# A change to a kernel

A Trainium2 kernel in raw Bass. Each change is traced through the code before it is run; then its result is given, and at the end why.

## The inputs

The reference program's inputs, by name, type and shape:

~~~text
x: float32 [1250, 512]
src: int32 [40000]
dst: int32 [40000]
L0_gnn_Wk: float32 [512, 256]
L0_gnn_bk: float32 [256]
L0_gnn_Wq: float32 [512, 256]
L0_gnn_bq: float32 [256]
L0_gnn_Wv: float32 [512, 256]
L0_gnn_bv: float32 [256]
L0_gnn_Wa: float32 [256, 512]
L0_gnn_ba: float32 [512]
L0_gnn_Wf: float32 [512, 512]
L0_gnn_bf: float32 [512]
L0_mix_Wq: float32 [512, 512]
L0_mix_bq: float32 [512]
L0_mix_Wk: float32 [512, 512]
L0_mix_bk: float32 [512]
L0_mix_Wv: float32 [512, 512]
L0_mix_bv: float32 [512]
L0_mix_Wo: float32 [512, 512]
L0_mix_bo: float32 [512]
L0_ffn_ln1_g: float32 [512]
L0_ffn_ln1_b: float32 [512]
L0_ffn_Wr: float32 [512, 64]
L0_ffn_codebook: float32 [64, 64]
L0_ffn_W1: float32 [64, 512, 256]
L0_ffn_b1: float32 [64, 256]
L0_ffn_W2: float32 [64, 256, 512]
L0_ffn_b2: float32 [64, 512]
L0_ffn_Ws1: float32 [512, 1024]
L0_ffn_bs1: float32 [1024]
L0_ffn_Ws2: float32 [1024, 512]
L0_ffn_bs2: float32 [512]
L0_ffn_ffln_g: float32 [512]
L0_ffn_ffln_b: float32 [512]
L0_ffn_Wf1: float32 [512, 256]
L0_ffn_bf1: float32 [256]
L0_ffn_Wf2: float32 [256, 512]
L0_ffn_bf2: float32 [512]
~~~

## The kernel

This version passes the check below. Parts that the changes do not touch are left out, as marked.

~~~python
from contextlib import ExitStack
import numpy as np
import concourse.bass as bass
from concourse import mybir
F32 = mybir.dt.float32
F32R = mybir.dt.float32r
BF16 = mybir.dt.bfloat16
F16 = mybir.dt.float16
I32 = mybir.dt.int32
U32 = mybir.dt.uint32
ALU = mybir.AluOpType
ACT = mybir.ActivationFunctionType
AX = mybir.AxisListType
N, D, P = 1250, 512, 125
T = N // P
KD = D // 128
# ... lines 17 to 20 left out
E, TOPK, DFF, DSH = 64, 2, 256, 1024
B = 128
RANKS = -(-N // B) * B
U = 4
# ... lines 25 to 27 left out
CHUNKS = [(0, 500), (500, 500), (1000, 250)]
# ... lines 29 to 32 left out
COLS = {}
for _name, _n in (("mbq", 4), ("gbq", 2), ("gbk", 2), ("ba", 4), ("bs1", 8), ("bf1", 2), ("g1", 4),
                  ("b1ln", 4), ("gf", 4), ("bfln", 4), ("eb1", 2 * E)):
    COLS[_name] = (sum(n for _, n in COLS.values()), _n)
NCOLS = sum(n for _, n in COLS.values())
ROWS = {"mbk": 0, "mbv": 1, "mbo": 2, "gbf": 3, "bs2": 4, "bf2": 5, "gbv": 6}
class Turns:
# ... lines 40 to 45 left out
    def bank(self, name, i):
        return self.place[name][i] % RING
    def filled(self, name, i):
        return self.place[name][i] + 1
    def read(self, g):
        return self.who[g], self.who[:g + 1].count(self.who[g])
    def group_read(self, name, i):
        return self.read(self.place[name][i])
TURNS = Turns([
# ... lines 55 to 57 left out
    ("mix_o", ["dve"] * 20),
    ("moT", ["act"] * 10),
    ("mix_wo", ["dve"] * 10),
    ("gnn_qk", ["act"] * 12),
# ... lines 62 to 76 stand in the diff
        eng.wait_ge(sem, value)
def block_kernel(nc, A, out):
    ctx = ExitStack()
    with ctx:
# ... lines 81 to 84 left out
        def sem(name):
            return ctx.enter_context(nc.semaphore(name))
# ... lines 87 to 92 left out
        ident = keep("ident", [128, 128], F32)
        cols = keep("cols", [128, NCOLS], F32)
        rows = keep("rows", [128, len(ROWS), D], F32)
        XR = keep("XR", [P, T, D], F32)
        st = keep("st", [P, T, 6], F32)
        mv = keep("mv", [P, T, 2], F32)
        mv2 = keep("mv2", [P, T, 2], F32)
        rs = keep("rs", [P, T], F32)
        eps = keep("eps", [P, 1], F32)
        Wr_s = keep("Wr_s", [128, KD, E], F32)
        cbT_s = keep("cbT_s", [E, E], F32)
        b2_s = keep("b2_s", [E, D], F32)
# ... lines 105 to 107 left out
        wtop = keep("wtop", [P, T, TOPK], F32)
# ... lines 109 to 164 left out
        tf = ph("tf", [P, 2, D], F32, 30)
        yz = ph("yz", [P, T, D], F32, 102)
        HM = ph("HM", [P, T, D], F32, 20)
        hT = ph("hT", [128, KD, N], F32, 60)
        Ws1_s = ph("Ws1_s", [128, KD, DSH], F32, 80)
        Ws2_s = ph("Ws2_s", [128, DSH // 128, D], F32, 0)
        hsT = ph("hsT", [128, 2, DSH // 128, 250], F32, 96)
        Wf1_s = ph("Wf1_s", [128, KD, DFF], F32, 16)
        Wf2_s = ph("Wf2_s", [128, 2, D], F32, 112)
# ... lines 174 to 180 left out
        combT = ph("combT", [E, N], F32, 54)
# ... lines 182 to 196 left out
        Yt = ph("Yt", [P, 2, TOPK, D], F32, 80)
        fz = ph("fz", [P, 2, D], F32, 88)
        fT = ph("fT", [128, KD, N], F32, 60)
        f1T = ph("f1T", [128, 2, N], F32, 96)
        outS = ph("outS", [P, 2, D], F32, 92)
        ps = ctx.enter_context(nc.psum_tensor("ps", [128, 8 * 512], F32))
        def bank(b, n, p=128, off=0):
            return ps[0:p, b * 512 + off:b * 512 + off + n]
# ... lines 205 to 217 left out
        ws1_in, ws2_in, wf1_in, wf2_in = sem("ws1_in"), sem("ws2_in"), sem("wf1_in"), sem("wf2_in")
        st_in = [sem(f"st_in{i}") for i in range(4)]
        w_in = [sem(f"w_in{u}") for u in range(U)]
        consts = sem("consts")
# ... lines 222 to 227 stand in the diff
        tk_made, ek_made, kf_made = sem("tk_made"), sem("ek_made"), sem("kf_made")
        kv_summed, kvb_made = sem("kv_summed"), sem("kvb_made")
        kv_used = sem("kv_used")
        split_made = sem("split_made")
# ... lines 232 to 244 left out
        y_made, z_made, z_out = sem("y_made"), sem("z_made"), sem("z_out")
# ... lines 246 to 253 left out
        yt_in = [sem(f"yt_in{i}") for i in range(2)]
        yt_used, fz_made = sem("yt_used"), sem("fz_made")
# ... lines 256 to 258 left out
        def col(name, i, n=1, p=128):
            o = COLS[name][0] + i
            return cols[0:p, o:o + n]
        def row(name, n=D):
            return rows[0:P, ROWS[name], 0:n]
        def in_range(group):
            return nc.s_assert_within(group, 0, EC // EG - 1, skip_runtime_bounds_check_because=
                                      "first group + count is at most the number of groups, as made on VectorE")
        @blk.sync
        def _(sp):
# ... lines 269 to 272 left out
            for j, w in enumerate(("mWqT", "mWkT", "mWvT")):
# ... lines 274 to 277 left out
            for j, w in enumerate(("gWq", "gWk", "gWv")):
# ... lines 279 to 281 left out
            sp.dma_start(b2_s[:, :], A["b2"]).then_inc(small_in, 16)
# ... lines 283 to 288 left out
            sp.wait_ge(filled, TURNS.filled("mix_o", 19))
            for j, w in enumerate(("src", "dst")):
# ... lines 291 to 303 left out
            sp.wait_ge(filled, TURNS.filled("gnn_f", 9))
            sp.dma_start(Ws2_s[:, :, :], A["Ws2"].rearrange("(k p) n -> p k n", p=128)).then_inc(ws2_in, 16)
            sp.dma_start(Wf1_s[:, :, :], A["Wf1"].rearrange("(p k) n -> p k n", k=KD)).then_inc(wf1_in, 16)
            sp.dma_start(Ws1_s[:, :, :], A["Ws1"].rearrange("(p k) n -> p k n", k=KD)).then_inc(ws1_in, 16)
# ... lines 308 to 319 left out
            sp.dma_start(Wf2_s[:, :, :], A["Wf2"].rearrange("(p k) n -> p k n", k=2)).then_inc(wf2_in, 16)
# ... lines 321 to 323 left out
            for t in range(T):
                if t >= 2:
                    sp.wait_ge(yt_used, t - 1)
                sp.dma_start(Yt[:, t % 2], y_v[t]).then_inc(yt_in[t % 2], 16)
# ... lines 328 to 334 left out
        def _(gp):
            nc.gpsimd.memset(ident[:, :], 0.0)
            nc.gpsimd.memset(eps[:, :], 1e-5)
# ... lines 338 to 340 left out
            nc.gpsimd.affine_select(out=ident[:, :], in_=ident[:, :], compare_op=ALU.not_equal, fill=1.0,
# ... lines 342 to 344 left out
            for t in range(T):
                gp.wait_ge(xn_made, t + 1)
                nc.gpsimd.tensor_tensor(XR[:, t, :], xs[:, t, :], xn[:, t, :], ALU.add)
            gp.drain()
            for t in range(T):
                nc.gpsimd.tensor_tensor(XR[:, t, :], XR[:, t, :], row("mbo"), ALU.add)
            gp.drain().then_inc(xr_made, 1)
            gp.wait_ge(act_read, TURNS.group_read("xnT", 8)[1])
            gp.wait_ge(dve_read, TURNS.group_read("xnT", 9)[1])
            nc.gpsimd.memset(vt[:, :, :, 128:129], 1.0)
            gp.drain().then_inc(consts, 1)
            gp.wait_ge(filled, TURNS.filled("mix_o", 19))
# ... lines 357 to 379 left out
            for b, (lo_b, n_b) in enumerate(at_range):
# ... lines 381 to 386 left out
            for i in range(4):
                gp.wait_ge(qk_out[i], 32)
            nc.gpsimd.memset(C[:, :, N:NQ], 0.0)
# ... lines 390 to 406 stand in the diff
            nc.gpsimd.memset(ones[:, :], 1.0)
            gp.drain()
            nc.gpsimd.tensor_copy(iotaE[:, :], iotaE_i[:, :])
            nc.gpsimd.affine_select(out=ltri[:, :], in_=ones[:, :], compare_op=ALU.is_gt, fill=0.0,
# ... lines 411 to 416 stand in the diff
                for t in range(T):
                    gp.indirect_dma_start(
                        out=list_d, out_offset=bass.IndirectOffsetOnAxis(ap=posi[:, k, t:t + 1], axis=0),
                        in_=toki[:, k, t:t + 1], in_offset=None).then_inc(list_made, 16)
            gp.wait_ge(list_made, 16 * TOPK * T)
            gp.wait_ge(dve_read, TURNS.group_read("rank", 2)[1])
# ... lines 423 to 426 left out
            def wait_alone(s, value, j=0):
                gp.wait_ge(s, value)
                nc.gpsimd.tensor_tensor(carry[:, j, :], eps[0:1, :], eps[0:1, :], ALU.add)
# ... lines 430 to 485 left out
        def _(v):
            V_ = nc.vector
            def reads(name, i):
                v.wait_ge(filled, TURNS.filled(name, i))
            def stats(src, mvt, tiles):
                for t in tiles:
                    V_.bn_stats(st[:, t, :], src[:, t, :])
                v.drain()
                for t in tiles:
                    V_.bn_aggr(mvt[:, t, :], st[:, t, :])
                v.drain().then_inc(ln_var, 1)
            def inverse_std(count):
                v.wait_ge(ln_std, count)
                V_.reciprocal(rs[:, :], rs[:, :])
                v.drain()
            def normalise(dst, src, mvt, t):
                return V_.tensor_scalar(dst, src, mvt[:, t, 0:1], rs[:, t:t + 1], ALU.subtract, ALU.mult)
# ... lines 503 to 507 left out
            for t in range(T):
                normalise(xn[:, t, :], xs[:, t, :], mv, t).then_inc(xn_made, 1)
            for t in range(1, T, 2):
                reads("xnT", t)
                V_.tensor_copy(xnT[:, :, t * P:t * P + P],
                               bank(TURNS.bank("xnT", t), 4 * P).rearrange("p (k n) -> p k n", k=4)).then_inc(dve_read, 1)
            for m in range(KD):
                for c, (o, n) in enumerate(CHUNKS):
                    i = 3 * m + c
                    v.wait_ge(feat_q, i + 1)
                    V_.scalar_tensor_tensor(qT[:, m, o:o + n], eq[:, i % 2, 0:n], 1.0, rq[:, i % 2, 0:n],
                                            ALU.min, ALU.add).then_inc(qT_made, 1)
# ... lines 520 to 522 left out
            for t in range(T):
                reads("mix_kv", 2 * t)
                V_.tensor_tensor(tk[:, t % 2, :], bank(TURNS.bank("mix_kv", 2 * t), D, P), row("mbk"), ALU.add).then_inc(dve_read, 1)
# ... lines 526 to 530 left out
                V_.tensor_tensor(vt[:, t % 2, :, 0:128], bank(TURNS.bank("mix_kv", 2 * t + 1), D, P).rearrange("p (k n) -> p k n", k=KD),
                                 row("mbv").rearrange("p (k n) -> p k n", k=KD), ALU.add).then_inc(dve_read, 1)
# ... lines 533 to 539 left out
            for p in range(KD):
                src = ps[:, (6 + p // 2) * 512 + (p % 2) * 129:(6 + p // 2) * 512 + (p % 2) * 129 + 129]
# ... lines 542 to 546 left out
            v.wait_ge(xr_made, 1)
            for t in range(T):
# ... lines 549 to 557 left out
                for i in range(2):
                    V_.tensor_tensor(mo[:, t, 256 * i:256 * i + 256].rearrange("p (k h d) -> p k h d", k=2, h=2),
                                     pairs[i][:, :, 0:128].rearrange("p k (h d) -> p k h d", h=2),
                                     zt[:, t % 2, 4 * i:4 * i + 4].rearrange("p (k h) -> p k h", k=2).unsqueeze(3).to_broadcast([P, 2, 2, 64]),
                                     ALU.mult).then_inc(dve_read, 1)
            for t in range(T):
                reads("mix_wo", t)
                V_.tensor_tensor(XR[:, t, :], bank(TURNS.bank("mix_wo", t), D, P), XR[:, t, :], ALU.add).then_inc(dve_read, 1)
# ... lines 566 to 570 left out
            for i in range(4):
                v.wait_ge(act_read, TURNS.group_read("gnn_qk", 3 * i + 2)[1])
# ... lines 573 to 579 left out
            for t in range(T):
                reads("gnn_v", t)
                V_.tensor_tensor(V[:, t, :, 0:3:2, :], bank(TURNS.bank("gnn_v", t), HEADS * DK, P).rearrange("p (h j d) -> p h j d", j=2, d=DK),
                                 row("gbv", HEADS * DK).rearrange("p (h j d) -> p h j d", j=2, d=DK), ALU.add).then_inc(dve_read, 1)
# ... lines 584 to 589 left out
            V_.tensor_tensor(ov[:, 2, :], ov[:, 0, :], ov[:, 1, :], ALU.mult)
            v.drain()
            V_.tensor_tensor(ov[:, 0, :], ov[:, 2, :], gi[:, 0, :], ALU.mult)
            V_.tensor_tensor(ov[:, 1, :], ov[:, 2, :], gi[:, 1, :], ALU.mult)
# ... lines 594 to 598 left out
            V_.tensor_scalar(lo, lo, -1.0, float(EC // EG), ALU.mult, ALU.add)
            v.drain()
            V_.tensor_scalar(lim[:, 4:5], hi, -1.0, None, ALU.add)
# ... lines 602 to 610 left out
            for b, (lo_b, n_b) in enumerate(at_range):
# ... lines 612 to 619 left out
            def keep_heads(i, step):
                if step == 0:
                    v.wait_ge(den_kept, i + 1)
                if step < 4:
                    a, o = step // 2, (step % 2) * (PIECE // 2)
                    V_.reciprocal(rden[:, a, o:o + PIECE // 2], rden[:, a, o:o + PIECE // 2])
# ... lines 626 to 631 left out
                V_.scalar_tensor_tensor(aggT[32 * (h % 4):32 * (h % 4) + 32, h // 4, o:o + HALF].rearrange("p (a n) -> p a n", a=2),
                                        sums_of(i, 96 * j, 32), 0.0, rden[32 * j + 32:32 * j + 64, :, :], ALU.max, ALU.mult)
                if step == 5:
                    v.drain().then_inc(head_kept, 1)
            for n in range(HEADS * 2 * T):
# ... lines 637 to 639 left out
                    v.wait_ge(att_used, n // 2 - 1)
                o = (i % 2) * HALF
                V_.tensor_tensor(att[:, n % 4, :, :], scores_of(n), C[:, s, o:o + HALF].rearrange("p (a n) -> p a n", a=2), ALU.mult).then_inc(att_made, 1)
                if n % 2 and i >= 1 and 1 <= s <= 6:
# ... lines 644 to 665 stand in the diff
                V_.tensor_scalar(prob[:, 5 * i:5 * i + 5, :], bank(TURNS.bank("logit", i), 5 * E, P).rearrange("p (t e) -> p t e", t=5),
                                 1 / 0.7, None, ALU.mult).then_inc(dve_read, 1)
            v.drain()
            V_.tensor_reduce(sm[:, 0, :], prob[:, :, :], axis=AX.X, op=ALU.max)
            v.drain()
            V_.tensor_scalar(sm[:, 0, :], sm[:, 0, :], -1.0, None, ALU.mult)
            v.drain().then_inc(lmax_made, 1)
            v.wait_ge(prob_exp, T)
            V_.reciprocal(sm[:, 1, :], sm[:, 1, :])
            v.drain()
            V_.tensor_tensor(prob[:, :, :], prob[:, :, :], sm[:, 1, :].unsqueeze(2).to_broadcast([P, T, E]), ALU.mult)
# ... lines 677 to 682 left out
            V_.tensor_tensor(sm[:, 2, :].unsqueeze(2), top8[:, :, 0:1], top8[:, :, 1:2], ALU.add)
            v.drain()
            V_.reciprocal(sm[:, 2, :], sm[:, 2, :])
# ... lines 686 to 688 left out
            V_.tensor_tensor(wtop[:, :, :], top8[:, :, 0:TOPK], sm[:, 2, :].unsqueeze(2).to_broadcast([P, T, TOPK]), ALU.mult)
# ... lines 690 to 693 left out
            V_.tensor_tensor(Mb[:, :, :], M1[:, :, :], M2[:, :, :], ALU.add)
            v.drain().then_inc(m_made, 1)
            V_.tensor_tensor(prob[:, :, :], M1[:, :, :], wtop[:, :, 0:1].to_broadcast([P, T, E]), ALU.mult)
            V_.tensor_tensor(tmpr[:, :, :], M2[:, :, :], wtop[:, :, 1:2].to_broadcast([P, T, E]), ALU.mult)
            v.drain()
            V_.tensor_tensor(prob[:, :, :], prob[:, :, :], tmpr[:, :, :], ALU.add)
            v.drain()
            V_.tensor_scalar(prob[:, :, :], prob[:, :, :], 4.0, None, ALU.mult)
            v.drain().then_inc(comb_made, 1)
            for i in range(2):
                reads("rank", i)
                V_.tensor_copy(rankS[:, 5 * i:5 * i + 5, :], bank(TURNS.bank("rank", i), 5 * E, P).rearrange("p (t e) -> p t e", t=5)).then_inc(dve_read, 1)
            reads("rank", 2)
            V_.tensor_reduce(sm[0:1, 5, 0:1], bank(TURNS.bank("rank", 2), E, 1), axis=AX.X, op=ALU.max).then_inc(dve_read, 1)
            v.drain()
            for k, M in ((0, M1), (1, M2)):
                V_.tensor_tensor(tmpr[:, :, :], M[:, :, :], rankS[:, :, :], ALU.mult)
                v.drain()
                V_.tensor_reduce(sm[:, 6 + k, :], tmpr[:, :, :], axis=AX.X, op=ALU.add)
                v.drain()
                V_.scalar_tensor_tensor(posf[:, k, :], sm[:, 6 + k, :], float(E), sm[:, 3 + k, :], ALU.mult, ALU.add)
# ... lines 715 to 717 left out
            V_.tensor_scalar(sm[0:1, 5, 1:2], sm[0:1, 5, 0:1], float(B - 1), None, ALU.add)
            v.drain()
            V_.tensor_copy(rounds[:, :], sm[0:1, 5, 1:2])
            v.drain()
            V_.tensor_single_scalar(rounds[:, :], rounds[:, :], B.bit_length() - 1, ALU.logical_shift_right)
            v.drain().then_inc(round_made, 1)
# ... lines 724 to 732 stand in the diff
                if not isinstance(r, int):
                    v.wait_ge(zg_in[U - 1], 16 * (GROUPS + 1) * r)
                V_.tensor_single_scalar(gat[:, :], lst[:, :], 1, ALU.logical_shift_right)
                v.drain().then_inc(gat_made, 1)
                def group(g, first):
                    for u in range(U):
# ... lines 739 to 741 left out
                        for k in range(KD):
                            i = V_.tensor_scalar(hgT[:, u % 2, k, :], bank(u % 2, B, 128, k * B), col("g1", k), col("b1ln", k), ALU.mult, ALU.add)
                        i.then_inc(tr_read, 1)
                group(0, True)
                with v.Fori(1, GROUPS) as g:
                    group(g, False)
            v.wait_ge(cols_in, 16)
            one_round(0)
# ... lines 750 to 777 stand in the diff
            def reads(name, i):
                a.wait_ge(filled, TURNS.filled(name, i))
            def std(mvt, count):
                a.wait_ge(ln_var, count)
                S_.activation(rs[:, :].unsqueeze(2), mvt[:, :, 1:2], ACT.Sqrt, bias=eps[:, :]).then_inc(ln_std, 1)
            std(mv, 1)
            for t in range(0, T, 2):
                reads("xnT", t)
                S_.copy(xnT[:, :, t * P:t * P + P], bank(TURNS.bank("xnT", t), 4 * P).rearrange("p (k n) -> p k n", k=4)).then_inc(act_read, 1)
            a.wait_ge(cols_in, 16)
            for m in range(KD):
                for c, (o, n) in enumerate(CHUNKS):
                    i = 3 * m + c
                    reads("mix_q", i)
# ... lines 792 to 794 left out
                    S_.activation(eq[:, i % 2, 0:n], b, ACT.Exp, bias=col("mbq", m))
                    S_.activation(rq[:, i % 2, 0:n], b, ACT.Relu, bias=col("mbq", m)).then_inc(act_read, 1)
                    a.drain().then_inc(feat_q, 1)
            a.wait_ge(qT_made, 12)
            for t in range(T):
# ... lines 800 to 802 left out
                S_.activation(ek[:, t % 2, :], tk[:, t % 2, :], ACT.Exp).then_inc(ek_made, 1)
            for t in range(T):
                reads("moT", t)
                S_.copy(moT[:, :, t * P:t * P + P], bank(TURNS.bank("moT", t), 4 * P).rearrange("p (k n) -> p k n", k=4)).then_inc(act_read, 1)
            for i in range(4):
                for c, (o, n) in enumerate(CHUNKS):
                    reads("gnn_qk", 3 * i + c)
                    if i >= 2 and c == 0:
                        a.wait_ge(split_made, i - 1)
                    S_.activation(fqk[:, i % 2, o:o + n], bank(TURNS.bank("gnn_qk", 3 * i + c), n), ACT.Identity,
                                  bias=col("gbq" if i < 2 else "gbk", i % 2)).then_inc(act_read, 1)
            a.wait_ge(filled, TURNS.filled("gnn_v", 9))
            a.wait_ge(range_made, 1)
            at_range = [a.value_load(ranges[b:b + 1, 1:2], min_val=1, max_val=EC // EG) for b in range(T)]
            def keep_counts(b):
                a.wait_ge(c_sum, b + 1)
                S_.copy(C[:, b, 0:N], ps[0:P, (b % 2) * 1536:(b % 2) * 1536 + N]).then_inc(c_kept, 1)
            for b, n_b in enumerate(at_range):
                if b == 0:
                    a.drain().then_inc(dA_used[0], 1)
                with a.Fori(0, n_b) as g:
                    a.drain()
                    a.wait_ge(dA_made[b], g + 1)
                    S_.activation(sqA[:, :, :], dA[:, :, :], ACT.Square).then_inc(dA_used[b], 1)
                    a.drain()
                    for j in range(EG):
                        a.wait_ge(oh_used[b], g * EG + j + 1)
                        S_.activation(ohA[:, j, :], sqA[:, j, :], ACT.Relu, bias=1.0, scale=-1.0).then_inc(ohA_made[b], 1)
# ... lines 831 to 835 left out
            def keep_den(i):
# ... lines 837 to 839 left out
                S_.activation(rden[:, :, :], sums_of(i, 0, 128), ACT.Identity, bias=tiny[:, :]).then_inc(den_kept, 1)
            for n in range(HEADS * 2 * T):
# ... lines 842 to 844 left out
                S_.activation(b, b, ACT.Exp, scale=float(DK) ** -0.5).then_inc(s_exp, 1)
                if s == 1 and n % 2 == 0 and i >= 1:
                    keep_den(i - 1)
            keep_den(HEADS - 1)
            for m in range(KD):
                for c, (o, n) in enumerate(CHUNKS):
# ... lines 851 to 859 stand in the diff
                                      bias=col("b1ln", k), scale=col("g1", k))
                i.then_inc(act_read, 1)
            for c, (o, n) in enumerate(CHUNKS):
                reads("rT", c)
                S_.copy(rTs[:, o:o + n], bank(TURNS.bank("rT", c), n, E)).then_inc(act_read, 1)
# ... lines 865 to 882 stand in the diff
                n = E * r + U * g + u
                a.wait_ge(h_done, n + 1)
                at_least(a, e_done, n - 1)
                for m in range(2):
                    i = S_.activation(ehT[:, u % 2, m, :], bank(2 + u % 2, B, 128, m * B), ACT.Silu,
                                      bias=cols[:, bass.ds(COLS["eb1"][0] + m + 2 * (U * g + u), 1)])
                i.then_inc(h_read, 1)
            def result(r, g, u):
# ... lines 891 to 893 left out
                S_.copy(eo[:, u, :], bank(4 + u % 2, D)).then_inc(e_read, 1)
            def one_round(r):
                def group(g, first):
                    for u in range(U):
                        hidden(r, g, u)
# ... lines 899 to 905 left out
                    group(g, False)
                result(r, GROUPS - 1, U - 1)
            one_round(0)
# ... lines 909 to 926 stand in the diff
            def turn(name, i):
                g = TURNS.place[name][i]
                if g >= RING:
                    who, count = TURNS.read(g - RING)
                    pe.wait_ge(act_read if who == "act" else dve_read, count)
                return TURNS.bank(name, i)
            def read_by_now(name, i):
                who, count = TURNS.group_read(name, i)
                pe.wait_ge(act_read if who == "act" else dve_read, count)
            pe.wait_ge(consts, 1)
            for t in range(T):
                pe.wait_ge(xn_made, t + 1)
                b = turn("xnT", t)
                for k in range(KD):
                    i = nc.tensor.transpose(bank(b, P, 128, k * P), xn[:, t, k:D:KD], ident[0:P, 0:P])
                i.then_inc(filled, 1)
            read_by_now("xnT", 8)
            read_by_now("xnT", 9)
            pe.wait_ge(mw_in, 48)
            for m in range(KD):
                for c, (o, n) in enumerate(CHUNKS):
                    b = turn("mix_q", 3 * m + c)
                    for k in range(KD):
                        i = MM(bank(b, n), mW[:, 0, k, m * 128:m * 128 + 128], xnT[:, k, o:o + n], start=k == 0, stop=k == KD - 1)
                    i.then_inc(filled, 1)
            def sum_kv(t):
                pe.wait_ge(kf_made, t + 1)
                read_by_now("mix_kv", 2 * t + 1)
                for p in range(KD):
                    i = MM(bank(6 + p // 2, 129, 128, (p % 2) * 129), kf[:, t % 2, p * 128:p * 128 + 128], vt[:, t % 2, p, :],
                           start=t == 0 and p % 2 == 0, stop=t == T - 1 and p % 2 == 1, skip_group_check=True)
                i.then_inc(kv_used, 1)
            for t in range(T):
                for w in range(2):
                    b = turn("mix_kv", 2 * t + w)
                    for k in range(KD):
                        i = MM(bank(b, D, P), xnT[:, k, t * P:t * P + P], mW[:, 1 + w, k, :], start=k == 0, stop=k == KD - 1)
                    i.then_inc(filled, 1)
# ... lines 965 to 970 left out
            for t in range(T):
                for i in range(2):
                    b = turn("mix_o", 2 * t + i)
                    for j in range(2):
                        k = MM(bank(b, 130, P, 130 * j), qT[:, 2 * i + j, t * P:t * P + P], kvb[:, 2 * i + j, :], start=True, stop=True)
                    k.then_inc(filled, 1)
            for t in range(T):
                read_by_now("mix_o", 2 * t + 1)
                b = turn("moT", t)
                for k in range(KD):
                    i = nc.tensor.transpose(bank(b, P, 128, k * P), mo[:, t, k * 128:k * 128 + 128], ident[0:P, 0:P])
                i.then_inc(filled, 1)
            pe.wait_ge(mwo_in, 16)
            for t in range(T):
                read_by_now("moT", t)
                b = turn("mix_wo", t)
                for k in range(KD):
                    i = MM(bank(b, D, P), moT[:, k, t * P:t * P + P], mWo[:, k, :], start=k == 0, stop=k == KD - 1)
                i.then_inc(filled, 1)
            pe.wait_ge(gw_in, 48)
            for i in range(4):
                for c, (o, n) in enumerate(CHUNKS):
                    b = turn("gnn_qk", 3 * i + c)
                    for k in range(KD):
                        j = MM(bank(b, n), gW[:, i // 2, k, (i % 2) * 128:(i % 2) * 128 + 128], xnT[:, k, o:o + n], start=k == 0, stop=k == KD - 1)
                    j.then_inc(filled, 1)
            for t in range(T):
                b = turn("gnn_v", t)
                for k in range(KD):
                    i = MM(bank(b, HEADS * DK, P), xnT[:, k, t * P:t * P + P], gW[:, 2, k, :], start=k == 0, stop=k == KD - 1)
                i.then_inc(filled, 1)
            for i in range(RING):
                read_by_now("gnn_v", 9 - i)
            pe.wait_ge(range_made, 1)
            at_range = [pe.value_load(ranges[b:b + 1, 1:2], min_val=1, max_val=EC // EG) for b in range(T)]
            for b, n_b in enumerate(at_range):
                if b >= 2:
                    pe.wait_ge(c_kept, b - 1)
                for o, n in BANKED:
                    i = MM(ps[0:P, (b % 2) * 1536 + o:(b % 2) * 1536 + o + n], zeros[0:1, 0:P], zeros[0:1, 0:n],
                           start=True, stop=False, skip_group_check=True)
                i.then_inc(oh_used[b], EG)
                with pe.Fori(0, n_b) as g:
                    for j in range(EG):
                        pe.wait_ge(oh_made[b], g * EG + j + 1)
                        pe.wait_ge(ohA_made[b], g * EG + j + 1)
                        for o, n in BANKED:
                            i = MM(ps[0:P, (b % 2) * 1536 + o:(b % 2) * 1536 + o + n], ohA[:, j, :], ohB[:, j, o:o + n],
# ... lines 1019 to 1021 left out
            def scores(n):
# ... lines 1023 to 1028 left out
                for a in range(2):
                    o = (i % 2) * HALF + a * PIECE
                    j = MM(scores_of(n)[:, a, :], Kst[:, h % 4, s * P:s * P + P], Qst[:, h % 4, o:o + PIECE], start=True, stop=True)
# ... lines 1032 to 1034 left out
            def sums(m):
# ... lines 1036 to 1039 left out
                for a in range(2):
                    for j in range(2):
                        h = 2 * (i // 2) + j
                        k = MM(sums_of(i, 64 * j, 64)[:, a, :], V[:, s, h // 2, j:j + 2, :], att[:, (2 * m + j) % 4, a, :],
# ... lines 1044 to 1058 left out
            for m in range(KD):
                for c, (o, n) in enumerate(CHUNKS):
                    b = turn("gnn_a", 3 * m + c)
                    for k in range(2):
                        i = MM(bank(b, n), Wa_s[:, k, m:D:KD], aggT[:, k, o:o + n], start=k == 0, stop=k == 1)
                    i.then_inc(filled, 1)
            read_by_now("gnn_a", 11)
            for t in range(T):
                b = turn("gnn_f", t)
                for k in range(KD):
                    i = MM(bank(b, D, P), h1T[:, k, t * P:t * P + P], Wf_s[:, k, :], start=k == 0, stop=k == KD - 1)
                i.then_inc(filled, 1)
            for t in range(T):
                pe.wait_ge(z_made, t + 1)
                b = turn("hT", t)
# ... lines 1074 to 1079 stand in the diff
                b = turn("rT", c)
                for k in range(KD):
                    i = MM(bank(b, n, E), Wr_s[:, k, :], hT[:, k, o:o + n], start=k == 0, stop=k == KD - 1)
                i.then_inc(filled, 1)
            read_by_now("rT", 2)
            for c in range(2):
                b = turn("logit", c)
# ... lines 1087 to 1092 stand in the diff
                for t in (range(5 * c, 5 * c + 5) if c < 2 else (T,)):
                    o = (t - 5 * c) * E
                    for q in range(min(t + 1, T)):
                        i = MM(bank(b, E, P, o), (ltri if q == t else ones)[:, :], Mb[:, q, :], start=q == 0, stop=q == min(t, T - 1))
                i.then_inc(filled, 1)
            pe.wait_ge(comb_made, 1)
            for c, (t0, n) in enumerate(((0, 4), (4, 4), (8, 2))):
                b = turn("combT", c)
# ... lines 1101 to 1129 stand in the diff
            R = pe.value_load(rounds[0:1, 0:1], min_val=1, max_val=RANKS // B)
            def transposes(r, g, u):
                n = E * r + U * g + u
                pe.wait_ge(zg_in[u], 16 * ((GROUPS + 1) * r + g + 1))
                at_least(pe, tr_read, n - 1)
                for k in range(KD):
                    i = nc.tensor.transpose(bank(u % 2, B, 128, k * B), Zg[:, u, k:D:KD], ident[:, :])
                i.then_inc(tr_done, 1)
            def hidden(r, g, u):
# ... lines 1139 to 1142 left out
                for m in range(2):
                    for k in range(KD):
                        i = MM(bank(2 + u % 2, B, 128, m * B), W1[u][:, k, m:DFF:2], hgT[:, u % 2, k, :], start=k == 0, stop=k == KD - 1)
                i.then_inc(h_done, 1)
            def result(r, g, u):
# ... lines 1148 to 1150 left out
                for m in range(2):
                    i = MM(bank(4 + u % 2, D), ehT[:, u % 2, m, :], W2[u][:, m, :], start=m == 0, stop=m == 1)
                i.then_inc(e_done, 1)
            def one_round(r):
                def group(g, first):
                    for u in range(U):
                        transposes(r, g, u)
                        if u:
                            hidden(r, g, u - 1)
# ... lines 1160 to 1163 left out
                        elif not first:
                            hidden(r, g - 1, U - 1)
# ... lines 1166 to 1169 left out
                hidden(r, GROUPS - 1, U - 1)
                result(r, GROUPS - 1, U - 2)
                result(r, GROUPS - 1, U - 1)
            one_round(0)
            with pe.If(R > 1):
                with pe.Fori(1, R) as r:
                    one_round(r)
# ... lines 1177 to 1207 stand in the diff
    g = {k: np.asarray(a) for k, a in inputs.items()}
    def pk(a, k):
        return a.reshape(128, k)
    def kp(a):
# ... lines 1212 to 1219 left out
    arrays = {
        "x": g["x"], "cols": cols, "rows": rows,
        "src": g["src"].reshape(EC, P).T, "dst": g["dst"].reshape(EC, P).T,
# ... lines 1223 to 1234 left out
~~~

## The check

Each version is built for the chip and then run in the instruction-level simulator with its race detector on. The run must end, and the outputs must be finite and agree with the reference within bounds. A version can fail by a data race, a semaphore race, a deadlock, NaN or inf, wrong values, a read of memory that it has not written, or a refusal by the build. The simulator fills memory that was never written with NaN and refuses most reads of bytes that still belong to an earlier tile.

## Change 1, to the kernel above

~~~diff
--- before.py
+++ after.py
@@ -62,15 +62,20 @@
     ("gnn_v", ["dve"] * 10),
     ("gnn_a", ["act"] * 12),
     ("gnn_f", ["dve"] * 10),
-    ("hT", ["act"] * 10),
+    ("hT", ["act", "dve"] * 5),
     ("rT", ["act"] * 3),
     ("logit", ["dve"] * 2),
+    ("hidden", ["act"] * 8),
     ("rank", ["dve"] * 3),
     ("combT", ["act"] * 3),
-    ("shared", (["act"] * 4) + (["act"] * 4 + ["dve"] * 2) * 4 + ["dve"] * 2),
-    ("fT", ["act"] * 10),
-    ("f1", ["act"] * 6),
-    ("f2", ["dve"] * 10),
+    ("shared", ["dve"] * 2), ("hidden", ["act"] * 4),
+    ("shared", ["dve"] * 2), ("hidden", ["act"] * 4),
+    ("shared", ["dve"] * 2), ("hidden", ["act"] * 4),
+    ("shared", ["dve"] * 4),
+    ("fT", ["act", "dve"] * 2), ("f1", ["act"] * 2),
+    ("fT", ["act", "dve"] * 2), ("f2", ["dve"] * 4), ("f1", ["act"] * 2),
+    ("fT", ["act", "dve"]), ("f2", ["dve"] * 4), ("f1", ["act"] * 2),
+    ("f2", ["dve"] * 2),
 ])
 def at_least(eng, sem, value):
     if not isinstance(value, int) or value > 0:
@@ -222,6 +227,9 @@
         filled = sem("filled")
         act_read, dve_read = sem("act_read"), sem("dve_read")
         ln_var, ln_std = sem("ln_var"), sem("ln_std")
+        y_var, y_std, z_var, z_std, f_var, f_std = (sem("y_var"), sem("y_std"), sem("z_var"), sem("z_std"),
+                                                    sem("f_var"), sem("f_std"))
+        xy_kept = sem("xy_kept")
         xn_made, xr_made = sem("xn_made"), sem("xr_made")
         feat_q = sem("feat_q")
         qT_made = sem("qT_made")
@@ -390,17 +398,16 @@
             nc.gpsimd.memset(Qst[:, :, N:NQ].bitcast(F32), 0.0)
             gp.drain().then_inc(pads_made, 1)
             z_v = z_d.rearrange("(t p) d -> t p d", p=P)
-            gp.wait_ge(filled, TURNS.filled("gnn_f", 9))
             for t in range(T):
                 gp.wait_ge(y_made, t + 1)
-                nc.gpsimd.tensor_tensor(XR[:, t, :], XR[:, t, :], yz[:, t, :], ALU.add)
-            gp.drain().then_inc(xr_made, 1)
+                nc.gpsimd.tensor_tensor(XR[:, t, :], XR[:, t, :], yz[:, t, :], ALU.add).then_inc(xy_kept, 1)
             for t in range(T):
                 gp.wait_ge(z_made, t + 1)
                 gp.dma_start(z_v[t], yz[:, t, :]).then_inc(z_out, 16)
             nc.gpsimd.iota(iotaE_i[:, :], pattern=[[1, E]], base=0, channel_multiplier=0)
             gp.wait_ge(z_out, 16 * T)
-            gp.wait_ge(act_read, TURNS.group_read("hT", 9)[1])
+            gp.wait_ge(act_read, TURNS.group_read("hT", 8)[1])
+            gp.wait_ge(dve_read, TURNS.group_read("hT", 9)[1])
             nc.gpsimd.iota(toki[:, :, :], pattern=[[1, TOPK], [TOPK * P, T]], base=0, channel_multiplier=TOPK)
             nc.gpsimd.memset(nobody[:, :], NOBODY)
             nc.gpsimd.memset(lst[:, :], NOBODY)
@@ -411,6 +418,9 @@
                                     base=0, pattern=[[1, P]], channel_multiplier=-1)
             gp.drain().then_inc(consts, 1)
             gp.dma_start(list_d.rearrange("(p n) o -> p (n o)", p=128), nobody[:, :]).then_inc(list_clear, 16)
+            gp.wait_ge(xy_kept, T)
+            for t in range(T):
+                nc.gpsimd.tensor_tensor(XR[:, t, :], XR[:, t, :], row("bf2"), ALU.add).then_inc(xy_kept, 1)
             gp.wait_ge(list_clear, 16)
             gp.wait_ge(pos_made, 1)
             for k in range(TOPK):
@@ -644,22 +654,37 @@
                     keep_heads(i - 1, s - 1)
             for step in range(6):
                 keep_heads(HEADS - 1, step)
-            for t in range(T):
-                reads("gnn_f", t)
-                V_.tensor_tensor(tf[:, t % 2, :], bank(TURNS.bank("gnn_f", t), D, P), row("gbf"), ALU.add).then_inc(dve_read, 1)
+            def spread(src, mvt, t, made):
+                V_.bn_stats(st[:, t, :], src)
                 v.drain()
-                V_.scalar_tensor_tensor(XR[:, t, :], tf[:, t % 2, :], 0.0, XR[:, t, :], ALU.max, ALU.add)
-            v.drain()
-            stats(XR, mv, range(T))
-            inverse_std(2)
-            for t in range(T):
-                normalise(yz[:, t, :], XR[:, t, :], mv, t).then_inc(y_made, 1)
-            v.drain()
-            stats(yz, mv2, range(T))
-            inverse_std(3)
-            v.wait_ge(xr_made, 2)
-            for t in range(T):
-                normalise(yz[:, t, :], yz[:, t, :], mv2, t).then_inc(z_made, 1)
+                V_.bn_aggr(mvt[:, t, :], st[:, t, :])
+                v.drain().then_inc(made, 1)
+            def norm_tile(dst, src, mvt, t, std):
+                v.wait_ge(std, t + 1)
+                V_.reciprocal(rs[:, t:t + 1], rs[:, t:t + 1])
+                v.drain()
+                return normalise(dst, src, mvt, t)
+            for t in range(T + 2):
+                if t < T:
+                    reads("gnn_f", t)
+                    V_.tensor_tensor(tf[:, t % 2, :], bank(TURNS.bank("gnn_f", t), D, P), row("gbf"), ALU.add).then_inc(dve_read, 1)
+                    v.drain()
+                    V_.scalar_tensor_tensor(XR[:, t, :], tf[:, t % 2, :], 0.0, XR[:, t, :], ALU.max, ALU.add)
+                    v.drain()
+                    spread(XR[:, t, :], mv, t, y_var)
+                if 1 <= t <= T:
+                    norm_tile(yz[:, t - 1, :], XR[:, t - 1, :], mv, t - 1, y_std).then_inc(y_made, 1)
+                    v.drain()
+                    spread(yz[:, t - 1, :], mv2, t - 1, z_var)
+                if t >= 2:
+                    v.wait_ge(xy_kept, t - 1)
+                    norm_tile(yz[:, t - 2, :], yz[:, t - 2, :], mv2, t - 2, z_std).then_inc(z_made, 1)
+            for t in range(1, T, 2):
+                reads("hT", t)
+                for k in range(KD):
+                    i = V_.tensor_scalar(hT[:, k, t * P:t * P + P], bank(TURNS.bank("hT", t), P, 128, k * P),
+                                         col("g1", k), col("b1ln", k), ALU.mult, ALU.add)
+                i.then_inc(dve_read, 1)
             V_.tensor_scalar(row("bs2"), row("bs2"), 0.25, None, ALU.mult)
             for i in range(2):
                 reads("logit", i)
@@ -724,9 +749,8 @@
             for c in range(5):
                 for k in range(2):
                     t = 2 * c + k
-                    g = shared_out(c, k)
-                    reads("shared", g)
-                    V_.scalar_tensor_tensor(HM[:, t, :], bank(TURNS.bank("shared", g), D, P), 0.25, row("bs2"), ALU.mult, ALU.add).then_inc(dve_read, 1)
+                    reads("shared", t)
+                    V_.scalar_tensor_tensor(HM[:, t, :], bank(TURNS.bank("shared", t), D, P), 0.25, row("bs2"), ALU.mult, ALU.add).then_inc(dve_read, 1)
             R = v.value_load(rounds[0:1, 0:1], min_val=1, max_val=RANKS // B)
             def one_round(r):
                 v.wait_ge(lst_in, 16 * (r + 1))
@@ -750,28 +774,39 @@
             with v.If(R > 1):
                 with v.Fori(1, R) as r:
                     one_round(r)
-            for t in range(T):
-                v.wait_ge(yt_in[t % 2], 16 * (t // 2 + 1))
-                V_.scalar_tensor_tensor(HM[:, t, :], Yt[:, t % 2, 0, :], wtop[:, t, 0:1], HM[:, t, :], ALU.mult, ALU.add)
-                v.drain()
-                V_.scalar_tensor_tensor(HM[:, t, :], Yt[:, t % 2, 1, :], wtop[:, t, 1:2], HM[:, t, :], ALU.mult, ALU.add)
-                v.drain().then_inc(yt_used, 1)
-            stats(HM, mv, range(T))
-            inverse_std(4)
-            for t in range(T):
-                if t >= 2:
-                    v.wait_ge(filled, TURNS.filled("fT", t - 2))
-                normalise(fz[:, t % 2, :], HM[:, t, :], mv, t).then_inc(fz_made, 1)
-                V_.tensor_tensor(XR[:, t, :], XR[:, t, :], row("bf2"), ALU.add)
-                v.drain()
-                V_.tensor_tensor(XR[:, t, :], XR[:, t, :], HM[:, t, :], ALU.add)
-            v.drain()
-            for t in range(T):
+            def f_read(t):
+                reads("fT", t)
+                for k in range(KD):
+                    i = V_.tensor_scalar(fT[:, k, t * P:t * P + P], bank(TURNS.bank("fT", t), P, 128, k * P),
+                                         col("gf", k), col("bfln", k), ALU.mult, ALU.add)
+                i.then_inc(dve_read, 1)
+            def output(t):
                 reads("f2", t)
                 if t >= 2:
                     v.wait_ge(out_sent[t % 2], 16 * (t // 2))
                 V_.tensor_tensor(outS[:, t % 2, :], bank(TURNS.bank("f2", t), D, P), XR[:, t, :], ALU.add).then_inc(dve_read, 1)
                 v.drain().then_inc(out_made, 1)
+            v.wait_ge(xy_kept, 2 * T)
+            for t in range(T + 3):
+                if t < T:
+                    v.wait_ge(yt_in[t % 2], 16 * (t // 2 + 1))
+                    V_.scalar_tensor_tensor(HM[:, t, :], Yt[:, t % 2, 0, :], wtop[:, t, 0:1], HM[:, t, :], ALU.mult, ALU.add)
+                    v.drain()
+                    V_.scalar_tensor_tensor(HM[:, t, :], Yt[:, t % 2, 1, :], wtop[:, t, 1:2], HM[:, t, :], ALU.mult, ALU.add)
+                    v.drain().then_inc(yt_used, 1)
+                    spread(HM[:, t, :], mv, t, f_var)
+                if 1 <= t <= T:
+                    if t >= 3:
+                        v.wait_ge(filled, TURNS.filled("fT", t - 3))
+                    norm_tile(fz[:, (t - 1) % 2, :], HM[:, t - 1, :], mv, t - 1, f_std).then_inc(fz_made, 1)
+                    V_.tensor_tensor(XR[:, t - 1, :], XR[:, t - 1, :], HM[:, t - 1, :], ALU.add)
+                if t >= 3 and t % 2:
+                    f_read(t - 2)
+                if t == T:
+                    for i in range(4):
+                        output(i)
+            for i in range(4, T):
+                output(i)
         @blk.scalar
         def _(a):
             S_ = nc.scalar
@@ -851,9 +886,16 @@
                     i = 3 * m + c
                     reads("gnn_a", i)
                     S_.activation(h1T[:, m, o:o + n], bank(TURNS.bank("gnn_a", i), n), ACT.Relu, bias=col("ba", m)).then_inc(act_read, 1)
-            std(mv, 2)
-            std(mv2, 3)
-            for t in range(T):
+            def std_tile(mvt, t, var, done):
+                a.wait_ge(var, t + 1)
+                S_.activation(rs[:, t:t + 1], mvt[:, t, 1:2], ACT.Sqrt, bias=eps[:, :]).then_inc(done, 1)
+            for t in range(T + 1):
+                if t < T:
+                    std_tile(mv, t, y_var, y_std)
+                if t:
+                    a.wait_ge(y_made, t)
+                    std_tile(mv2, t - 1, z_var, z_std)
+            for t in range(0, T, 2):
                 reads("hT", t)
                 for k in range(KD):
                     i = S_.activation(hT[:, k, t * P:t * P + P], bank(TURNS.bank("hT", t), P, 128, k * P), ACT.Identity,
@@ -865,18 +907,21 @@
             a.wait_ge(lmax_made, 1)
             for t in range(T):
                 S_.activation(prob[:, t, :], prob[:, t, :], ACT.Exp, bias=sm[:, 0, t:t + 1], accum_out=sm[:, 1, t:t + 1]).then_inc(prob_exp, 1)
+            def shared_hidden(c):
+                for i in range(4):
+                    reads("hidden", 4 * c + i)
+                    for k in range(2):
+                        j = S_.activation(hsT[:, c % 2, 2 * i + k, :], bank(TURNS.bank("hidden", 4 * c + i), 250, 128, 250 * k), ACT.Silu, bias=col("bs1", 2 * i + k))
+                    j.then_inc(act_read, 1)
+            a.wait_ge(z_out, 16 * T)
+            shared_hidden(0)
+            shared_hidden(1)
             for c, tiles in enumerate(((0, 4), (4, 4), (8, 2))):
                 reads("combT", c)
                 S_.copy(combT[:, tiles[0] * P:(tiles[0] + tiles[1]) * P], bank(TURNS.bank("combT", c), tiles[1] * P, E)).then_inc(act_read, 1)
-            for c in range(5):
-                if c >= 2:
-                    a.wait_ge(filled, TURNS.filled("shared", shared_out(c - 2, 1)))
-                for i in range(4):
-                    g = shared_hid(c, i)
-                    reads("shared", g)
-                    for k in range(2):
-                        j = S_.activation(hsT[:, c % 2, 2 * i + k, :], bank(TURNS.bank("shared", g), 250, 128, 250 * k), ACT.Silu, bias=col("bs1", 2 * i + k))
-                    j.then_inc(act_read, 1)
+            for c in range(2, 5):
+                a.wait_ge(filled, TURNS.filled("shared", 2 * c - 3))
+                shared_hidden(c)
             a.wait_ge(round_made, 1)
             R = a.value_load(rounds[0:1, 0:1], min_val=1, max_val=RANKS // B)
             def hidden(r, g, u):
@@ -909,18 +954,27 @@
             with a.If(R > 1):
                 with a.Fori(1, R) as r:
                     one_round(r)
-            std(mv, 4)
-            for t in range(T):
+            def f_read(t):
                 reads("fT", t)
                 for k in range(KD):
                     i = S_.activation(fT[:, k, t * P:t * P + P], bank(TURNS.bank("fT", t), P, 128, k * P), ACT.Identity,
                                       bias=col("bfln", k), scale=col("gf", k))
                 i.then_inc(act_read, 1)
-            for c, (o, n) in enumerate(CHUNKS):
+            def f1_read(c):
+                o, n = CHUNKS[c]
                 for m in range(2):
                     i = 2 * c + m
                     reads("f1", i)
                     S_.activation(f1T[:, m, o:o + n], bank(TURNS.bank("f1", i), n), ACT.Silu, bias=col("bf1", m)).then_inc(act_read, 1)
+            for t in range(T):
+                std_tile(mv, t, f_var, f_std)
+                if t >= 2 and t % 2 == 0:
+                    f_read(t - 2)
+                if t == 5:
+                    f1_read(0)
+            f1_read(1)
+            f_read(8)
+            f1_read(2)
         @blk.tensor
         def _(pe):
             MM = nc.tensor.matmul
@@ -1074,6 +1128,7 @@
                 for k in range(KD):
                     i = nc.tensor.transpose(bank(b, P, 128, k * P), yz[:, t, k:D:KD], ident[0:P, 0:P])
                 i.then_inc(filled, 1)
+            read_by_now("hT", 8)
             read_by_now("hT", 9)
             pe.wait_ge(small_in, 48)
             for c, (o, n) in enumerate(CHUNKS):
@@ -1087,6 +1142,26 @@
                 for t in range(5):
                     i = MM(bank(b, E, P, t * E), rTs[:, (5 * c + t) * P:(5 * c + t + 1) * P], cbT_s[:, :], start=True, stop=True)
                 i.then_inc(filled, 1)
+            pe.wait_ge(ws1_in, 16)
+            pe.wait_ge(ws2_in, 16)
+            def shared_hidden(c):
+                for g in range(4):
+                    b = turn("hidden", 4 * c + g)
+                    for k2 in range(2):
+                        for k in range(KD):
+                            i = MM(bank(b, 250, 128, 250 * k2), Ws1_s[:, k, (2 * g + k2) * 128:(2 * g + k2 + 1) * 128],
+                                   hT[:, k, c * 250:c * 250 + 250], start=k == 0, stop=k == KD - 1)
+                    i.then_inc(filled, 1)
+            def shared_rows(c):
+                read_by_now("hidden", 4 * c + 3)
+                for t in (2 * c, 2 * c + 1):
+                    b = turn("shared", t)
+                    MM(bank(b, D, P), combT[:, t * P:t * P + P], b2_s[:, :], start=True, stop=False)
+                    for k in range(DSH // 128):
+                        i = MM(bank(b, D, P), hsT[:, c % 2, k, (t % 2) * P:(t % 2) * P + P], Ws2_s[:, k, :], start=False, stop=k == DSH // 128 - 1)
+                    i.then_inc(filled, 1)
+            shared_hidden(0)
+            shared_hidden(1)
             pe.wait_ge(m_made, 1)
             for c in range(3):
                 b = turn("rank", c)
@@ -1101,29 +1176,11 @@
                 for t in range(n):
                     i = nc.tensor.transpose(bank(b, P, E, t * P), prob[:, t0 + t, :], ident[0:P, 0:P])
                 i.then_inc(filled, 1)
-            pe.wait_ge(ws1_in, 16)
-            pe.wait_ge(ws2_in, 16)
-            def shared_rows(c):
-                read_by_now("shared", shared_hid(c, 3))
-                if c == 0:
-                    read_by_now("combT", 2)
-                for k2 in range(2):
-                    t = 2 * c + k2
-                    b = turn("shared", shared_out(c, k2))
-                    MM(bank(b, D, P), combT[:, t * P:t * P + P], b2_s[:, :], start=True, stop=False)
-                    for k in range(DSH // 128):
-                        i = MM(bank(b, D, P), hsT[:, c % 2, k, k2 * P:k2 * P + P], Ws2_s[:, k, :], start=False, stop=k == DSH // 128 - 1)
-                    i.then_inc(filled, 1)
-            for c in range(5):
-                for g in range(4):
-                    b = turn("shared", shared_hid(c, g))
-                    for k2 in range(2):
-                        for k in range(KD):
-                            i = MM(bank(b, 250, 128, 250 * k2), Ws1_s[:, k, (2 * g + k2) * 128:(2 * g + k2 + 1) * 128],
-                                   hT[:, k, c * 250:c * 250 + 250], start=k == 0, stop=k == KD - 1)
-                    i.then_inc(filled, 1)
-                if c:
-                    shared_rows(c - 1)
+            read_by_now("combT", 2)
+            for c in range(3):
+                shared_rows(c)
+                shared_hidden(c + 2)
+            shared_rows(3)
             shared_rows(4)
             for i in range(RING):
                 read_by_now("shared", len(TURNS.place["shared"]) - 1 - i)
@@ -1177,31 +1234,41 @@
             pe.wait_ge(tr_read, R * E)
             pe.wait_ge(h_read, R * E)
             pe.wait_ge(e_read, R * E)
-            for t in range(T):
-                pe.wait_ge(fz_made, t + 1)
-                b = turn("fT", t)
-                for k in range(KD):
-                    i = nc.tensor.transpose(bank(b, P, 128, k * P), fz[:, t % 2, k:D:KD], ident[0:P, 0:P])
-                i.then_inc(filled, 1)
-            pe.wait_ge(wf1_in, 16)
-            pe.wait_ge(wf2_in, 16)
-            for c, (o, n) in enumerate(CHUNKS):
-                read_by_now("fT", min(T - 1, (o + n) // P - 1))
+            def f_transposed(tiles):
+                for t in tiles:
+                    pe.wait_ge(fz_made, t + 1)
+                    b = turn("fT", t)
+                    for k in range(KD):
+                        i = nc.tensor.transpose(bank(b, P, 128, k * P), fz[:, t % 2, k:D:KD], ident[0:P, 0:P])
+                    i.then_inc(filled, 1)
+            def f1(c):
+                o, n = CHUNKS[c]
+                last = (o + n) // P - 1
+                read_by_now("fT", last)
+                read_by_now("fT", last - 1)
                 for m in range(2):
                     b = turn("f1", 2 * c + m)
                     for k in range(KD):
                         i = MM(bank(b, n), Wf1_s[:, k, m:DFF:2], fT[:, k, o:o + n], start=k == 0, stop=k == KD - 1)
                     i.then_inc(filled, 1)
-            for t in range(T):
-                read_by_now("f1", 2 * min(2, t // 4) + 1)
-                b = turn("f2", t)
-                for k in range(2):
-                    i = MM(bank(b, D, P), f1T[:, k, t * P:t * P + P], Wf2_s[:, k, :], start=k == 0, stop=k == 1)
-                i.then_inc(filled, 1)
-def shared_hid(c, i):
-    return i if c == 0 else 4 + 6 * (c - 1) + i
-def shared_out(c, k):
-    return 4 + 6 * c + 4 + k if c < 4 else 4 + 6 * 4 + k
+            def f2(tiles):
+                for t in tiles:
+                    read_by_now("f1", 2 * min(2, t // 4) + 1)
+                    b = turn("f2", t)
+                    for k in range(2):
+                        i = MM(bank(b, D, P), f1T[:, k, t * P:t * P + P], Wf2_s[:, k, :], start=k == 0, stop=k == 1)
+                    i.then_inc(filled, 1)
+            pe.wait_ge(wf1_in, 16)
+            pe.wait_ge(wf2_in, 16)
+            f_transposed(range(0, 4))
+            f1(0)
+            f_transposed(range(4, 8))
+            f2(range(0, 4))
+            f1(1)
+            f_transposed(range(8, T))
+            f2(range(4, 8))
+            f1(2)
+            f2(range(8, T))
 def kernel(**inputs):
     import concourse.bacc as bacc
     from concourse.bass_utils import run_bass_kernel_spmd
~~~

### Trace

**1. The diff, hunk by hunk.**
- `TURNS`: `hT` and `fT` alternate act/dve; `shared` splits into `hidden` and `shared`, both in several entries; `f1`, `f2`, `fT` interleave. Alters PSUM bank places and `filled`, `act_read`, `dve_read` counts.
- Semaphores: `y_var, y_std, z_var, z_std, f_var, f_std, xy_kept` are new.
- Pool: the wait on `gnn_f` 9 goes; the XR+yz add counts `xy_kept` instead of `xr_made`; there are two hT waits; `bf2` is added to XR.
- VectorE: per-tile `spread`/`norm_tile` on st, mv, mv2, rs, yz; odd hT tiles; a new shared index; a pipelined final phase on HM, fz, fT, XR, outS.
- ScalarE: `std_tile`, even hT and fT tiles, `shared_hidden` before combT, a `z_out` wait, interleaved `f1_read`.
- TensorE: the same order changes; `shared_hid`/`shared_out` removed.

**2. Does PE order equal the place order?** PE issues hT, rT, logit, hidden 0-7, rank, combT, then rows(0), hidden(2), rows(1), hidden(3), rows(2), hidden(4), rows(3), rows(4). The table gives hidden x8, rank 3, combT 3, three times (shared 2, hidden 4), shared 4. They agree. At the end PE issues fT0-3, f1 0-1, fT4-7, f2 0-3, f1 2-3, fT8-9, f2 4-7, f1 4-5, f2 8-9; the table agrees entry by entry. `filled` counts are therefore right, provided `place` appends for a repeated name. That constructor is in lines 40 to 45, left out; `hidden`, `shared`, `fT`, `f1` and `f2` repeat, so an overwriting constructor would fail at build. This cannot be decided from the printed lines.

**3. Do readers follow the same order per engine?** VectorE: hT odd, logit, rank, shared 0-9. In the last loop `f_read(t - 2)` runs at t=3,5,7,9 (tiles 1,3,5,7), `output(0..3)` at t=10, `f_read(9)` at t=11, then outputs 4-9. Table dve order: fT1,3,5,7, f2 0-3, fT9, f2 4-9. Equal. ScalarE: hT even, rT, hidden 0-7, combT, hidden 8-19; then fT0 (t=2), fT2 (t=4), f1 0-1 (t=5), fT4 (t=6), fT6 (t=8), f1 2-3, fT8, f1 4-5. Equal to the act order.

**4. Y/Z loop: deadlock, or a race on `rs`?** Trip t=0: VectorE raises `y_var` to 1; ScalarE writes rs[0], `y_std`=1. Trip 1: VectorE spreads tile 1 (`y_var`=2), inverts rs[0], writes yz[0], `y_made`=1, then `z_var`=1. ScalarE at t=1 writes rs[1], waits `y_made` 1 and `z_var` 1, rewrites rs[0]. That rewrite follows the y normalise through `y_made`. Trip 2: z tile 0 waits `xy_kept` 1 and `z_std` 1. Trip 5 runs y 5, yz 4, z 3. Trip 10: yz[9], z[8]; ScalarE t=10 supplies `z_std` 10; trip 11: z[9] with `xy_kept` 10. No wait points to a later trip.
The Trainium skill's VectorE page says DRAIN does not by itself make a same-engine read-after-write safe without a wait. Here explicit `v.drain()` calls stand between `bn_stats`, `bn_aggr`, `reciprocal` and their readers, rather than reliance on the automatic flush. These orders close.

**5. XR and yz on Pool.** Pool reads yz[t] after `y_made` t+1; VectorE's in-place z write waits `xy_kept` t+1. The read precedes the overwrite. The `bf2` add starts after `gp.wait_ge(xy_kept, T)`, and VectorE's last-phase XR add waits `2 * T`=20. Only Pool raises `xy_kept`. Printed consumers of `xr_made` now need only 1. The removed `gnn_f` 9 wait is implied for work after the loop: `y_made` 10 follows `reads("gnn_f", 9)`.

**6. yz is now written while gnn_f still runs.** Tile 0 lands at 102 KiB while PE still reads h1T and Wf_s. Do they overlap yz (10*512*4 = 20,480 bytes, 102..122)? Their placements are left out. SP reloads 0..20 (Ws2, Wf1) and 80..96 (Ws1) only after `filled` gnn_f 9, which is consistent with gnn_f operands there, but does not prove it. No printed conflict. tf (30..34) keeps its place.

**7. hsT is written earlier.** It takes 2*8*250*4 = 16,000 bytes at 96, so it overlaps yz. ScalarE waits `z_out` 160, so the stores have read yz; PE's reads of yz precede `filled` for rT, already awaited; Pool's add precedes `z_made`. Slot reuse: c=2 waits shared 1, c=3 shared 3, c=4 shared 5, each the last row using that slot. Placements of routing buffers are left out; no printed one falls in 96..112.

**8. VectorE reads `col("g1")` before its own `cols_in` wait.** Is cols written by then? ScalarE runs `a.wait_ge(cols_in, 16)` before `feat_q`, and VectorE waits `feat_q` long before hT. The load is ordered through ScalarE. Operands are legal: PSUM in, fp32 SBUF out, two [128,1] scalars of one dtype. The hT consumers wait tiles 8 and 9, covering both engines; Pool likewise.

**9. Shared rows and experts.** `shared_rows(0)` needs combT: `read_by_now("combT", 2)` stands before it. Row slices `(t % 2) * P` match tiles 2c, 2c+1. HM now reads `shared` t directly. RING's value is left out; for a RING of six, the last six groups are hidden 18-19 and shared 6-9. Hidden 19 is awaited in `shared_rows(4)` and shared 6-9 by the loop, so the banks the experts take are read.

**10. Final phase under waits.** With a ring of six, number the entries from fT0=0. f2 0 (10) needs f1 0 (4) read, done at ScalarE t=5; that needs fT3 read at VectorE t=5, whose fz 3 was made at t=4. f2 3 (13) needs fT5 (7), read at VectorE t=7. f1 2-3 (14, 15) need fT6, fT7, read at t=8 and t=9. VectorE blocks at t=10 in `output(0..3)`, but PE reaches f2 3 before f1(1), so it moves. fT8 (16) needs f2 0 read by output(0); `fz_made` 10 is raised before the outputs. fT9 (17) needs output(1). `f_read(9)` then closes. ScalarE's t=9 needs `f_var` 10 from VectorE t=9, before `f_std` 10 is needed at t=10. No cycle.

**11. Memory there.** Yt 80..88, fz 88..92, outS 92..96, f1T 96..105.8, fT 60..79.5, Wf2 112..116 and HM 20..40 are disjoint, so overlapping the phases is safe. fz slot reuse at trip t waits fT t-3, the last reader. rs and mv reuse follow VectorE drains and `f_var`. f1(c) awaits `last` and `last - 1`, one per engine; for chunk 2 these are 9 and 8.

**12. Weighing.** No printed line yields a fault. The riskiest new access is hsT over yz, closed by `a.wait_ge(z_out, 16 * T)`. The remaining doubts are the unseen `Turns` constructor and unseen placements at 96..122. The forecast is a pass.

Verdict before the run: it passes the check (chance of passing: 80 in 100).

### Result

The version passed the check.

## Why change 1 passed

A near version failed with a data race:

~~~text
RaceCondition: Single-core race (core 0)
READ(f1T_158) without proper synchronization with prior op WRITE(f1T_158) which is Activation instruction #1019, but this READ is only synchronized with Activation instructions through #1018.
Prior Instruction I-5683 : ACT Activation wait:S[filled]>=193 out=[dt.float32@f1T_158_set+1750:[[2500, 128], [1, 500]]] in=[dt.float32@ps_set:[[4096, 128], [1, 500]], dt.float32@cols_50_set+21:[[166, 128], [1, 1]], 1, 0] func=ActivationFunctionType.Silu  update:S[act_read]++1
[cut]
~~~

From that version to this one:

~~~diff
--- before.py
+++ after.py
@@ -971,8 +971,8 @@
                 if t >= 2 and t % 2 == 0:
                     f_read(t - 2)
-                if t == 6:
+                if t == 5:
                     f1_read(0)
+            f1_read(1)
             f_read(8)
-            f1_read(1)
             f1_read(2)
         @blk.tensor
~~~

TensorE's waits on `act_read` are counts taken from the `TURNS` table: `self.who[:g + 1].count(self.who[g])`. They mean the right read only while ScalarE performs its reads in table order. That rule comes from the code, and the most delicate place is the tail.

Counted from fT0, the table's act turns are fT0, fT2, f1 0, f1 1, fT4, fT6, f1 2, f1 3, fT8, f1 4, f1 5. The passing code follows this through `if t == 5:` with `f1_read(0)`, then `f1_read(1)`, `f_read(8)`, `f1_read(2)`.

The near version read fT0, fT2, fT4, f1 0, f1 1, fT6, fT8, f1 2, f1 3. `f2(range(4, 8))` waits for f1 3, the eighth act turn; there the eighth read was f1 2, and f1 3 was the ninth. The message agrees: the unsynchronised write starts at f1T+1750 = 1250 + 500, which is m = 1 of chunk 1, and the reader is synchronised through #1018, one short of #1019. The reader is likely the first matmul of `f2(range(4, 8))` that takes m = 1; the message does not print it.

The near version's later `f1_read(0)`, at t == 6, left f1 1 fifth against a wait of four. It was likely still ordered through `f_std` and `fz_made` before `f2(range(0, 4))`.

The trace in hindsight. Step 3 decided it: it lists ScalarE's order as "f1 2-3, fT8, f1 4-5" and finds it equal to the table, which is the property the near version broke. Step 2's PE order supplies the other half. Steps 2, 6, 7, 9 and 10 rested on left-out lines: the `Turns` constructor, the placements of the gnn_f operands and routing buffers, and a RING of six. The pass settles that repeated names in the table build, and that the checker reported no race on yz or hsT. It does not settle the chip, which was not run. Step 12 ranked hsT over yz as the riskiest access; the near run shows that the f1 turn order is at least as fragile.

To carry over. When waits are counts taken from an order table and a change interleaves two kinds of read on one engine, list that engine's reads in program order and match them to the table entry by entry, through the code after the loop.
